# A change to a kernel

A Trainium2 kernel in raw Bass. Each change is traced through the code before it is run; then its result is given, and at the end why.

## The kernel

This version passes the check below. Parts that the changes do not touch are left out, as marked.

~~~python
# ... lines 1 to 3 stand in the diff
from concourse import mybir
P = 128
ALU = mybir.AluOpType
ACT = mybir.ActivationFunctionType
AX = mybir.AxisListType
F32 = mybir.dt.float32
BF16 = mybir.dt.bfloat16
I32 = mybir.dt.int32
LAYERS = 4
# ... lines 13 to 16 left out
SILU = "silu_and_others"
SHIFT_A, SCALE_A, GATE_A, SHIFT_B, SCALE_B, GATE_B = range(6)
class Signals:
    def __init__(self, nc, ctx, prefix):
        self.nc, self.prefix, self.made = nc, prefix, {}
        ctx.callback(self.clear)
    def __getitem__(self, name):
        if name not in self.made:
            self.made[name] = self.nc.alloc_semaphore(name=f"{self.prefix}_{name}")
        return self.made[name]
    def clear(self):
        self.nc.clear_and_free_semaphores(list(self.made.values()))
# ... lines 29 to 32 left out
    core = Core()
    core.nc, core.ctx = nc, ctx
    core.B, core.S, core.D = x_in.shape
    def sb(name, shape, dt=F32):
        return ctx.enter_context(nc.sbuf_tensor(name, shape, dt))
    core.x = sb("x", [P, core.B, core.S])
    core.mod = sb("mod", [P, LAYERS, 6, core.B])
    core.ident = sb("ident", [P, P])
    core.mean_w = sb("mean_w", [P, P])
    core.center_w = sb("center_w", [P, P])
    core.eps = sb("eps", [P, 1])
    return core
def stage_load(core, T):
    nc, B, S = core.nc, core.B, core.S
    TT = B * S // P
    with ExitStack() as ctx:
        sg = Signals(nc, ctx, "ld")
        def sb(name, shape, dt=F32):
            return ctx.enter_context(nc.sbuf_tensor(name, shape, dt))
        xin = sb("xin", [P, TT, P])
        cT = sb("cT", [P, LAYERS, B])
        silu = sb("silu", [P, LAYERS, B])
# ... lines 55 to 59 left out
        ps_x = ctx.enter_context(nc.psum_tensor("ps_x", [P, 2, 4, P], F32))
# ... lines 61 to 64 left out
        block = ctx.enter_context(nc.Block())
        @block.sync
        def _(sp):
            sp.dma_start(xin[:, :, :], T["L0_attn_x"].rearrange("b (t p) d -> p (b t) d", p=P)).then_inc(sg["x_in"], 16)
            for l in range(LAYERS):
                sp.dma_start(wmod[:, l, :], T[f"L{l}_wmod"]).then_inc(sg["w_in"], 16)
        @block.scalar
        def _(act):
            for l in range(LAYERS):
                with nc.allow_non_contiguous_dma("small"):
                    act.dma_start(cT[:, l, :], T[f"L{l}_c"].rearrange("b d -> d b")).then_inc(sg["c_in"], 16)
            act.wait_ge(sg["c_in"], 16 * LAYERS)
            nc.scalar.activation(den[:, :, :], cT[:, :, :], ACT.Exp, scale=-1.0).then_inc(sg["exp"], 1)
        @block.gpsimd
        def _(pool):
            pool.memset(core.ident[:, :], 0.0).then_inc(sg["zero"], 1)
# ... lines 81 to 83 left out
            pool.affine_select(out=core.ident[:, :], in_=core.ident[:, :], compare_op=ALU.not_equal, fill=1.0,
                               base=0, pattern=[[-1, P]], channel_multiplier=1).then_inc(sg["ident"], 1)
            pool.wait_ge(sg["ident"], 1)
            pool.wait_ge(sg["const"], 2)
            pool.tensor_tensor(core.center_w[:, :], core.ident[:, :], core.mean_w[:, :], ALU.subtract).then_inc(sg["const"], 1)
        @block.tensor
        def _(pe):
            pe.wait_ge(sg["ident"], 1)
# ... lines 92 to 98 left out
            pe.wait_ge(sg["silu"], 1)
# ... lines 100 to 111 left out
            nc.vector.tensor_tensor(silu[:, :, :], cT[:, :, :], den[:, :, :], ALU.mult).then_inc(sg["silu"], 1)
# ... lines 113 to 122 left out
            nc.vector.tensor_copy(graw[:, :, 1, :], mods[:, :, GATE_B, :]).then_inc(sg["gate"], 1)
# ... lines 124 to 127 left out
            nc.vector.tensor_scalar(gsign[:, :, :, :], graw[:, :, :, :], 0.0, 2.0, ALU.is_ge, ALU.mult).then_inc(sg["gate"], 1)
            dve.wait_ge(sg["gate"], 2)
            nc.vector.tensor_scalar(gsign[:, :, :, :], gsign[:, :, :, :], -1.0, None, ALU.add).then_inc(sg["gate"], 1)
# ... lines 131 to 134 left out
def stage_store(core, out):
    nc, B, S = core.nc, core.B, core.S
    TT = B * S // P
    groups = TT // 4
    with ExitStack() as ctx:
        sg = Signals(nc, ctx, "st")
        xo = ctx.enter_context(nc.sbuf_tensor("xo", [P, TT, P], F32))
        ps_x = ctx.enter_context(nc.psum_tensor("ps_xo", [P, 2, 4, P], F32))
        x_flat = core.x[:, :, :].rearrange("p b s -> p (b s)")
        dst = out.rearrange("b (t p) d -> p (b t) d", p=P)
        block = ctx.enter_context(nc.Block())
# ... lines 146 to 155 left out
        def _(dve):
            for g in range(groups):
                dve.wait_ge(sg["x_turned"], g + 1)
                nc.vector.tensor_copy(xo[:, 4 * g:4 * g + 4, :], ps_x[:, g % 2, :, :]).then_inc(sg["x_copied"], 1)
        @block.sync
        def _(sp):
            for g in range(groups):
                sp.wait_ge(sg["x_copied"], g + 1)
                sp.dma_start(dst[:, 4 * g:4 * g + 4, :], xo[:, 4 * g:4 * g + 4, :]).then_inc(sg["stored"], 16)
            sp.wait_ge(sg["stored"], 16 * groups)
def wait(eng, sem, value):
    if not isinstance(value, int) or value > 0:
        eng.wait_ge(sem, value)
def pairs(eng, count, body):
    body(0, 0)
    if count > 1:
        body(1, 1)
    if count > 2:
        with eng.Fori(1, count // 2) as i:
            body(2 * i, 0)
            body(2 * i + 1, 1)
class AdaNorm:
    def __init__(self, core, ctx, sg, layer, shift, scale, buffers=None):
        nc = core.nc
        self.core, self.sg, self.layer, self.shift, self.scale = core, sg, layer, shift, scale
        self.items = core.B // 2
        W = self.W = 2 * core.S
# ... lines 183 to 191 left out
        sg, core = self.sg, self.core
# ... lines 193 to 204 left out
        nc, sg, core = self.core.nc, self.sg, self.core
# ... lines 206 to 221 left out
        nc, sg, core = self.core.nc, self.sg, self.core
# ... lines 223 to 233 left out
def add_residual(core, sg, dve, n, tmp, b, layer, gate):
    xb = core.x[:, bass.ds(b, 1), :].rearrange("p b s -> p (b s)")
    return core.nc.vector.scalar_tensor_tensor(out=xb, in0=tmp, scalar=core.mod[:, layer, gate, bass.ds(b, 1)],
                                               in1=xb, op0=ALU.mult, op1=ALU.add)
def items_loop(eng, count, body):
    body(0, 0)
    if count > 1:
        with eng.Fori(1, count) as n:
            body(n, None)
class SmallHeads:
    H, DH = 16, 8
    def __init__(self, core, ctx, sg, name, causal, v_cols):
        nc, S = core.nc, core.S
        self.core, self.sg, self.causal, self.v_cols = core, sg, causal, v_cols
        def sb(n, shape, dt=F32):
            return ctx.enter_context(nc.sbuf_tensor(f"{name}_{n}", shape, dt))
        def psum(n, shape, dt=F32):
            return ctx.enter_context(nc.psum_tensor(f"{name}_{n}", shape, dt))
# ... lines 252 to 272 left out
        sg, nc = self.sg, self.core.nc
# ... lines 274 to 280 left out
    def pe(self, pe, n, j):
        sg, H = self.sg, self.H
# ... lines 283 to 293 left out
        def turn(h):
            pe.wait_ge(sg["exp"], H * n + h + 1)
            wait(pe, sg["probT"], H * n + h - 1)
            for qt, kt in self.blocks:
                last = pe.transpose(self.ps_t[:, h % 2, kt, qt * P:(qt + 1) * P],
                                    self.prob[:, h % 3, qt, kt * P:(kt + 1) * P], self.core.ident[:, :])
            last.then_inc(sg["turned"], 1)
# ... lines 301 to 317 left out
    def dve(self, dve, n, j):
        nc, sg, H = self.core.nc, self.sg, self.H
        def copy(h):
            dve.wait_ge(sg["turned"], H * n + h + 1)
# ... lines 322 to 341 left out
    def act(self, act, n, j):
        nc, sg, H = self.core.nc, self.sg, self.H
        for h in range(H):
            act.wait_ge(sg["max"], H * n + h + 1)
            wait(act, sg["turned"], H * n + h - 2)
# ... lines 347 to 353 left out
    def dve_out(self, dve, n, j, recip, out):
        nc, sg, H = self.core.nc, self.sg, self.H
        dve.wait_ge(sg["exp"], H * (n + 1))
        nc.vector.reciprocal(recip, self.total[:, j, :, :]).then_inc(sg["recip"], 1)
# ... lines 358 to 364 left out
def shape_constants(T):
    f32 = np.float32
    out = {}
    S, DH, H = T["L0_attn_x"].shape[1], 8, 16
# ... lines 369 to 380 left out
    def spread(w, swap, group):
        to = np.zeros(w.shape[:-1] + (4, P), w.dtype)
        for h in range(H):
            src = (h // 4 if group else h) * DH
            for d in range(DH):
                to[..., h // 4, 32 * (h % 4) + d] = w[..., src + (d ^ 1 if swap else d)]
        return to
    twice = lambda low, high: low + np.roll(high, DH, axis=-1)
    wq, bq, wk, bk = (T["L2_attn_" + name] for name in ("Wq", "bq", "Wk", "bk"))
    out["L2_w_q"] = twice(spread(wq, False, False), spread(wq, True, False))
    out["L2_b_q"] = np.ascontiguousarray(twice(spread(bq, False, False), spread(bq, True, False)).T)
    same = lambda v: twice(v, v)
    out["L2_w_k"] = np.stack([same(spread(wk, s == 1, True)) for s in range(2)], 1)
    b = np.stack([same(spread(bk, s == 1, True)).T for s in range(2)], 1)
# ... lines 395 to 407 stand in the diff
    N2 = 2 * T["L0_attn_A_log"].shape[1]
    out["mamba_sel"] = np.repeat(np.eye(N2, dtype=f32)[:, :, None], P, axis=2)
    DIM, WIN = 64, 32
    half = np.arange(0, DIM, 2, dtype=f32)
    inv_freq = (f32(1.0) / f32(10000.0) ** (half / f32(DIM))).astype(f32)
    tok = np.arange(S, dtype=f32)
    ang = (tok[:, None] * inv_freq[None]).astype(f32).astype(np.float64)
    base = ((half + f32(0.4 * DIM)) / f32(1.4 * DIM)).astype(np.float64)
    zoom = base[None] ** ((tok - S // 2) / (WIN // 2)).astype(np.float64)[:, None]
    rope = np.zeros((S, 2, 2, DIM), np.float64)
    for a, m in enumerate((8.0 * zoom, 1.0 / zoom)):
        c, s = np.cos(ang) * m, np.sin(ang) * m
        rope[:, a, 0] = np.concatenate([c, c], 1)
        rope[:, a, 1] = np.concatenate([-s, s], 1)
    out["L1_rope"] = np.ascontiguousarray((2.0 ** LIFT * rope).reshape(2, P, 2, 2, DIM).transpose(1, 0, 2, 3, 4)).astype(f32)
    i, c = (np.arange(P) % WIN)[:, None], np.arange(2 * WIN)[None]
    seen = (c >= i) & (c <= i + WIN)
    mask = np.where(seen, 0.0, -1e30).astype(f32)
    start = np.where(seen & ~((np.arange(P)[:, None] < WIN) & (c < WIN)), 0.0, -1e30).astype(f32)
# ... lines 427 to 432 left out
    FF = T["L1_ffn_W2"].shape[1]
    FT = (FF + P - 1) // P
    LL = qs.shape[0]
    tiles = lambda v: np.pad(v, ((0, 0), (0, FT * P - FF))).reshape(LL, FT, P).transpose(0, 2, 1)
    w2 = np.pad(T["L1_ffn_W2"], ((0, 0), (0, FT * P - FF), (0, 0)))
# ... lines 438 to 456 left out
def stage_binary_ffn(core, T):
    nc, B, S = core.nc, core.B, core.S
    H = T["L3_ffn_w1"].shape[0]
    HT = H // P
    W = 2 * S
    with ExitStack() as ctx:
        sg = Signals(nc, ctx, "bf")
        def sb(name, shape, dt=F32):
            return ctx.enter_context(nc.sbuf_tensor("bf_" + name, shape, dt))
        def psum(name, shape, dt=F32):
            return ctx.enter_context(nc.psum_tensor("bf_" + name, shape, dt))
        ln = AdaNorm(core, ctx, sg, 3, SHIFT_B, SCALE_B)
# ... lines 469 to 474 left out
        hid = sb("hid", [P, 2, HT, W])
        tmp = sb("tmp", [P, 2, W])
        ps_w = psum("ps_w", [P, 2, HT, P])
        ps_h = psum("ps_h", [P, HT, W])
        ps_o = psum("ps_o", [P, 2, W])
        items = B // 2
        block = ctx.enter_context(nc.Block())
        @block.sync
        def _(sp):
            sp.dma_start(raw[:, 0, :, :], T["L3_ffn_w1"].rearrange("(t p) d -> p t d", p=P)).then_inc(sg["w_in"], 16)
            sp.dma_start(raw[:, 1, :, :].rearrange("p t c -> p (t c)"), T["L3_ffn_w2"]).then_inc(sg["w_in"], 16)
            with nc.allow_non_contiguous_dma("biases"):
                sp.dma_start(b1[:, :], T["L3_ffn_b1"].rearrange("(t p) -> p t", p=P)).then_inc(sg["b_in"], 16)
                sp.dma_start(b2[:, :], T["L3_ffn_b2"].rearrange("(p a) -> p a", a=1)).then_inc(sg["b_in"], 16)
        @block.tensor
        def _(pe):
# ... lines 491 to 497 left out
            pe.wait_ge(sg["ln_normed"], items)
            pe.wait_ge(sg["h"], items)
            def item(n, j):
# ... lines 501 to 512 left out
        def _(act):
# ... lines 514 to 521 left out
            def item(n, j):
# ... lines 523 to 531 left out
        def _(dve):
# ... lines 533 to 551 left out
            def item(n, j):
                dve.wait_ge(sg["biased"], n + 1)
                for k in range(2):
                    last = add_residual(core, sg, dve, n, tmp[:, j, k * S:(k + 1) * S], 2 * n + k, 3, GATE_B)
                last.then_inc(sg["added"], 1)
            pairs(dve, items, item)
class Quantizer:
    STEPS = 11
    def __init__(self, core, sb, sg, name, blocks):
        self.nc, self.sg, self.name = core.nc, sg, name
# ... lines 562 to 569 left out
        nc, sg, name = self.nc, self.sg, self.name
# ... lines 571 to 575 left out
        sg, name = self.sg, self.name
# ... lines 577 to 580 left out
    def dve(self, dve, n, src, dst, read=0):
        nc, sg, name, shape = self.nc, self.sg, self.name, [P, self.blocks, 16]
# ... lines 583 to 585 left out
        def done(ins):
            step[0] += 1
            ins.then_inc(sg[name + "_step"], 1)
            dve.wait_ge(sg[name + "_step"], self.STEPS * n + step[0])
# ... lines 590 to 617 left out
def stage_fp4_ffn(core, T):
    nc, B, S = core.nc, core.B, core.S
    I = T["L0_ffn_w_gate"].shape[0]
    IT = (I + P - 1) // P
    IB = I // 16
    DB = P // 16
    rows = [min(P, I - t * P) for t in range(IT)]
    with ExitStack() as ctx:
        sg = Signals(nc, ctx, "fp")
        def sb(name, shape, dt=F32):
            return ctx.enter_context(nc.sbuf_tensor("fp_" + name, shape, dt))
        def psum(name, shape, dt=F32):
            return ctx.enter_context(nc.psum_tensor("fp_" + name, shape, dt))
        ln = AdaNorm(core, ctx, sg, 0, SHIFT_B, SCALE_B)
        WB = 2 * IT * DB + IB
# ... lines 633 to 641 left out
        gate = sb("gate", [P, 2, I])
        hid = sb("hid", [P, 2, I])
        hidq = sb("hidq", [P, 2, I])
        hidT = sb("hidT", [P, IT, S])
        h_fixed = sb("h_fixed", [P, 2, S])
        ps_a = psum("ps_a", [P, 512])
        ps_b = psum("ps_b", [P, 512])
        ps_g = psum("ps_g", [P, 2, 512])
# ... lines 650 to 654 left out
        down = wraw[:, 2 * IT * DB:WB, :].rearrange(flat)
        block = ctx.enter_context(nc.Block())
# ... lines 657 to 672 left out
        def _(pool):
# ... lines 674 to 678 left out
                pool.tensor_copy(h_fixed[:, j, :], ln.h[:, bass.ds(n, 1), :].rearrange("p b s -> p (b s)")).then_inc(sg["h_fixed"], 1)
# ... lines 680 to 685 left out
            def item(n, j, nxt=2):
                if nxt == 2:
                    fixed(n + 2, j)
                if nxt:
                    qx.pool(pool, n + 1)
                qh.pool(pool, n)
            run(pool, first, item)
        @block.tensor
        def _(pe):
# ... lines 695 to 700 left out
            def turn_weights():
                pe.wait_ge(sg["qw_done"], 1)
                m = 0
                for k in range(2):
                    for t in range(IT):
                        wait(pe, sg["wT"], m - 1)
                        src = wraw[:, (k * IT + t) * DB:(k * IT + t + 1) * DB, :].rearrange(flat)
# ... lines 708 to 746 left out
            def item(n, j, nxt=2):
# ... lines 748 to 756 left out
        def _(act):
# ... lines 758 to 762 left out
            def weights():
# ... lines 764 to 773 left out
            def gates(n):
# ... lines 775 to 793 left out
            def item(n, j, nxt=2):
# ... lines 795 to 804 left out
        def _(dve):
# ... lines 806 to 809 left out
            def hidden(n):
                dve.wait_ge(sg["silu"], n + 1)
                wait(dve, sg["qh_sign"], n)
                nc.vector.tensor_tensor(hid[:, :, :], gate[:, :, :], ps_u[:, :, 0:I], ALU.mult).then_inc(sg["hid"], 1)
# ... lines 814 to 817 left out
            def residual(n):
                dve.wait_ge(sg["out"], n + 1)
                add_residual(core, sg, dve, n, ps_o[:, 0:S], n, 0, GATE_B).then_inc(sg["added"], 1)
            def first():
                weights = qw.dve(dve, 0, wraw[:, :, :], wraw[:, :, :])
# ... lines 823 to 831 left out
            def item(n, j, nxt=2):
# ... lines 833 to 843 left out
def stage_gqa_attention(core, T):
    nc, B, S = core.nc, core.B, core.S
    H, DH, R, K, TOP = 16, 8, 4, 32, 16
    PAIRS, GROUPS = H // 2 * B, H // R * B
    ITEM = H // 2
    SLOTS = ITEM * (B + 4)
    with ExitStack() as ctx:
        sg = Signals(nc, ctx, "gq")
        def sb(name, shape, dt=F32):
            return ctx.enter_context(nc.sbuf_tensor("gq_" + name, shape, dt))
        def psum(name, shape, dt=F32):
            return ctx.enter_context(nc.psum_tensor("gq_" + name, shape, dt))
        ln = AdaNorm(core, ctx, sg, 2, SHIFT_A, SCALE_A)
# ... lines 857 to 884 left out
        LOADS = 9
        block = ctx.enter_context(nc.Block())
# ... lines 887 to 1097 left out
        def _(dve):
# ... lines 1099 to 1118 left out
            def maxima(p):
# ... lines 1120 to 1136 left out
            def normalise(G):
# ... lines 1138 to 1141 left out
                turned = ps_x[:, 1, :].rearrange("p (t r c) -> p t r c", t=2, r=R)
# ... lines 1143 to 1149 left out
            def residual(n):
                dve.wait_ge(sg["biased"], n + 1)
                add_residual(core, sg, dve, n, tmp[:, n % 2, :], n, 2, GATE_A).then_inc(sg["added"], 1)
# ... lines 1153 to 1166 left out
def stage_diff_attention(core, T):
    nc, B, S = core.nc, core.B, core.S
    H, DH, R, K = 16, 8, 4, 32
    PAIRS, GROUPS = H // 2 * B, H // R * B
# ... lines 1171 to 1173 left out
        sg = Signals(nc, ctx, "df")
        def sb(name, shape, dt=F32):
            return ctx.enter_context(nc.sbuf_tensor("df_" + name, shape, dt))
        def psum(name, shape, dt=F32):
            return ctx.enter_context(nc.psum_tensor("df_" + name, shape, dt))
        ln = AdaNorm(core, ctx, sg, 1, SHIFT_A, SCALE_A)
# ... lines 1180 to 1209 left out
        LOADS = 8
        block = ctx.enter_context(nc.Block())
# ... lines 1212 to 1222 left out
        def _(pool):
            pool.memset(v[:, :, :, :, :], 0.0).then_inc(sg["v_zero"], 1)
            pool.memset(nmax[:, :, :, :], 0.0).then_inc(sg["blank"], 1)
            pool.wait_ge(sg["v_zero"], 1)
            pool.memset(v[:, :, :, :, DH:DH + 1], 1.0).then_inc(sg["blank"], 1)
# ... lines 1228 to 1480 left out
            def residual(n):
                dve.wait_ge(sg["biased"], n + 1)
                add_residual(core, sg, dve, n, tmp[:, n % 2, :], n, 1, GATE_A).then_inc(sg["added"], 1)
# ... lines 1484 to 1502 left out
    nc, B, S = core.nc, core.B, core.S
# ... lines 1504 to 1506 left out
        sg = Signals(nc, ctx, "ca")
        def sb(name, shape, dt=F32):
            return ctx.enter_context(nc.sbuf_tensor("ca_" + name, shape, dt))
        def psum(name, shape, dt=F32):
            return ctx.enter_context(nc.psum_tensor("ca_" + name, shape, dt))
        ln = AdaNorm(core, ctx, sg, 3, SHIFT_A, SCALE_A)
# ... lines 1513 to 1523 left out
        h_fixed = sb("h_fixed", [P, 2, S])
# ... lines 1525 to 1529 left out
        block = ctx.enter_context(nc.Block())
# ... lines 1531 to 1541 left out
        def _(sp):
            for k, name in enumerate(("L3_attn_w_q", "L3_attn_w_k", "L3_attn_w_v")):
                sp.dma_start(w[:, k, :, :], T[name].rearrange("(t p) i -> p t i", p=P)).then_inc(sg["w_in"], 16)
            sp.dma_start(w[:, 3, :, :], T["L3_w_oT"].rearrange("(t p) i -> p t i", p=P)).then_inc(sg["w_in"], 16)
# ... lines 1546 to 1552 left out
            def item(n, j):
                pool.wait_ge(sg["h"], B // 2)
                wait(pool, sg["scores"], n - 1)
                wait(pool, sg["h_turned"], n - 1)
                pool.tensor_copy(h_fixed[:, j, :], ln.h[:, bass.ds(n, 1), :].rearrange("p b s -> p (b s)")).then_inc(sg["h_fixed"], 1)
# ... lines 1558 to 1581 left out
            def turn(n, j):
                pe.wait_ge(sg["normed"], n + 1)
                wait(pe, sg["probT"], n - 1)
                for m in range(3):
                    last = pe.transpose(ps_t[:, j, m, :], prob[:, j, m, :], core.ident[:, :])
                last.then_inc(sg["turned"], 1)
# ... lines 1588 to 1620 left out
            def exps(n, j):
                act.wait_ge(sg["max"], n + 1)
                nc.scalar.activation(prob[:, j, 0, :], prob[:, j, 0, :], ACT.Exp, bias=nmax[:, j, 0:1], accum_out=total[:, j, 0:1])
                nc.scalar.activation(prob[:, j, 1:3, :], prob[:, j, 1:3, :], ACT.Exp, bias=nmax[:, j, 1:2],
                                     accum_out=total[:, j, 1:2]).then_inc(sg["exp"], 1)
            def turned(n, j):
                act.wait_ge(sg["turned"], n + 1)
                wait(act, sg["mixed"], n - 1)
                act.copy(probT[:, j, :, :], ps_t[:, j, 0:3, :]).then_inc(sg["probT"], 1)
# ... lines 1630 to 1672 left out
            def residual(n, j):
                dve.wait_ge(sg["out"], n + 1)
                add_residual(core, sg, dve, n, ps_c[:, j, 1, :], n, 3, GATE_A).then_inc(sg["added"], 1)
# ... lines 1676 to 1683 left out
def stage_local_transformer(core, T):
    nc, B, S = core.nc, core.B, core.S
    L = T["L1_ffn_Wqkv"].shape[0]
    INNER = T["L1_ffn_Wqkv"].shape[2] // 3
    DH, WIN = 64, 32
    H = INNER // DH
    FF = T["L1_ffn_W2"].shape[1]
    FT = (FF + P - 1) // P
    WINDOWS = S // WIN
    frows = [min(P, FF - t * P) for t in range(FT)]
    with ExitStack() as ctx:
        sg = Signals(nc, ctx, "lt")
        def sb(name, shape, dt=F32):
            return ctx.enter_context(nc.sbuf_tensor("lt_" + name, shape, dt))
        def psum(name, shape, dt=F32):
            return ctx.enter_context(nc.psum_tensor("lt_" + name, shape, dt))
        z = sb("z", [P, 2, WINDOWS, 8, WIN])
        parts = z[:, :, :, :, :].rearrange("p a w i q -> p (a w i q)").rearrange("p (k w) -> p k w", k=8)
        ln = AdaNorm(core, ctx, sg, 1, SHIFT_B, SCALE_B, [parts[:, 0:2, :], parts[:, 2:6, :]])
# ... lines 1703 to 1736 left out
        hid = sb("hid", [P, FT, S])
        ps = psum("ps", [P, 4, 2 * 512])
# ... lines 1739 to 1745 left out
        AT = (A, C, A, C)
        FRONT, FOLD, BACK, AHEAD = 2, 2, 3, 2
        block = ctx.enter_context(nc.Block())
# ... lines 1749 to 1855 left out
                pool.tensor_tensor(qk[:, u, :, :], qk[:, u, :, :], rot[:, u % 2, :, :], ALU.add).then_inc(sg["added"], 1)
# ... lines 1857 to 1880 left out
        def _(pe):
# ... lines 1882 to 1929 left out
            def weigh(m, i, to):
                t, pair = i // 2, i % 2
                for w in (2 * pair, 2 * pair + 1):
                    for k in range(2):
                        r, c = 64 * k, 512 * k + 256 * (w % 2)
                        copy, i_w = window(4 * t + w, k)
# ... lines 1936 to 1952 left out
            def up(n, k, to):
                for t in range(FT):
                    c = FF * (1 - k) + P * t
                    last = pe.matmul(to[0:frows[t], S * t:S * t + S], w_1[:, c:c + frows[t]], xn[:, :], start=True, stop=True)
                last.then_inc(sg["f_up"], 1)
            def down(n):
                pe.wait_ge(sg["ffn_h"], n.n + 1)
                for t in range(FT):
                    last = pe.matmul(Bb[:, 0:S], w_2[0:frows[t], t, :], hid[0:frows[t], t, :], start=(t == 0), stop=(t == FT - 1))
                last.then_inc(sg["f_down"], 1)
# ... lines 1963 to 2045 left out
        def _(act):
# ... lines 2047 to 2067 left out
            def exps(m, t):
                act.wait_ge(sg["s_read"], 2 * m.n + t + 1)
                nc.scalar.activation(prob[:, t, :, :], prob[:, t, :, :], ACT.Exp).then_inc(sg["exp"], 1)
# ... lines 2071 to 2156 left out
        def _(dve):
# ... lines 2158 to 2163 left out
            def rotate(m, u):
                a, t = UNITS[u]
                src = AT[u].rearrange("p (h d) -> p h d", h=H)
# ... lines 2167 to 2209 left out
            def hidden(n):
# ... lines 2211 to 2266 left out
def stage_mamba(core, T):
    nc, B, S = core.nc, core.B, core.S
    C2 = T["L0_attn_conv_b"].shape[0]
    CT = C2 // P
    R = T["L0_attn_W_dt"].shape[0]
    N = T["L0_attn_A_log"].shape[1]
# ... lines 2273 to 2276 left out
    with ExitStack() as ctx:
        sg = Signals(nc, ctx, "mb")
        def sb(name, shape, dt=F32):
            return ctx.enter_context(nc.sbuf_tensor("mb_" + name, shape, dt))
        def psum(name, shape, dt=F32):
            return ctx.enter_context(nc.psum_tensor("mb_" + name, shape, dt))
        ln = AdaNorm(core, ctx, sg, 0, SHIFT_A, SCALE_A)
        w_in = sb("w_in", [P, 4, P])
# ... lines 2285 to 2304 left out
        rows = nc.dram_tensor("mb_rows", [2, N * S], F32).ap()
# ... lines 2306 to 2316 left out
        LOADS = 15
        SOON = 4
        flat = "p a b -> p (a b)"
        block = ctx.enter_context(nc.Block())
        def run(eng, ahead, here, phase, back):
            def item(n, j, more=True):
# ... lines 2323 to 2407 left out
        def _(pe):
# ... lines 2409 to 2413 left out
            def spread(n, j, g):
# ... lines 2415 to 2483 left out
        def _(act):
# ... lines 2485 to 2499 left out
            def phase(n, j, g):
# ... lines 2501 to 2521 left out
                if g == 4:
# ... lines 2523 to 2528 left out
                    nc.scalar.activation(soft[:, :, :], soft[:, :, :], ACT.Exp, scale=-1.0).then_inc(sg["soft_exp"], 1)
                    act.wait_ge(sg["soft_exp"], n + 1)
                    nc.scalar.activation(soft[:, :, :], soft[:, :, :], ACT.Ln, bias=one[:, 0:1]).then_inc(sg["soft_log"], 1)
            def back(n, j, g):
                if g == 1:
                    act.wait_ge(sg["out"], n + 1)
                    wait(act, sg["added"], n - 1)
# ... lines 2536 to 2540 left out
        def _(dve):
# ... lines 2542 to 2544 left out
            dve.wait_ge(sg["w_in"], 16 * LOADS)
            dve.wait_ge(sg["A_exp"], 1)
            nc.vector.tensor_scalar(A[:, :, :], A[:, :, :], -1.0, None, ALU.mult).then_inc(sg["A"], 1)
            def here(n, j, g):
# ... lines 2549 to 2551 left out
                nc.vector.tensor_tensor_scan(state[:, g % 2, :, :, :].rearrange("p a b s -> p (a b s)"),
                                             decay[:, g % 2, :, :, :].rearrange("p a b s -> p (a b s)"),
                                             drive[:, g % 2, :, :, :].rearrange("p a b s -> p (a b s)"), 0.0,
                                             ALU.mult, ALU.add).then_inc(sg["scanned"], 1)
# ... lines 2556 to 2558 left out
                nc.vector.tensor_tensor(read[:, g % 2, :, :, :], state[:, g % 2, :, :, :],
                                        ps_n[:, :, :, :].to_broadcast([P, CT, 2, S]), ALU.mult).then_inc(sg["read"], 1)
            def phase(n, j, g):
                if g == 5:
# ... lines 2563 to 2565 left out
                    for t in range(CT):
                        last = nc.vector.tensor_scalar(dt[:, j, t, :], ps_a[:, t, :], cols[:, 1, t:t + 1], 0.0, ALU.add, ALU.max)
# ... lines 2568 to 2570 left out
                    nc.vector.tensor_tensor(dt[:, j, :, :].rearrange(flat), dt[:, j, :, :].rearrange(flat), soft[:, :, :].rearrange(flat),
                                            ALU.add).then_inc(sg["dt"], 1)
            def back(n, j, g):
# ... lines 2574 to 2578 left out
                                            ALU.mult).then_inc(sg["y_gated"], 1)
                if g == 3:
                    dve.wait_ge(sg["biased"], n + 1)
                    add_residual(core, sg, dve, n, tmp[:, j, :], n, 0, GATE_A).then_inc(sg["added"], 1)
            def idle(n, j, g):
                pass
            run(dve, idle, here, phase, back)
def stage_moe(core, T):
# ... lines 2587 to 2594 stand in the diff
            return ctx.enter_context(nc.sbuf_tensor("mo_" + name, shape, dt))
# ... lines 2596 to 2623 stand in the diff
            sp.dma_start(wr[:, :], T["L2_ffn_router_w"]).then_inc(sg["w_in"], 16)
            sp.dma_start(br[:, 0, :], T["L2_ffn_router_b"].rearrange("(a n) -> a n", a=1).to_broadcast([P, E])).then_inc(sg["w_in"], 16)
# ... lines 2626 to 2750 stand in the diff
    with ExitStack() as ctx:
        core = open_core(nc, ctx, T["L0_attn_x"])
        stage_load(core, T)
        for stage in STAGES:
            stage(core, T)
        stage_store(core, out)
def kernel(**inputs):
    import concourse.bacc as bacc
    from concourse.bass_utils import run_bass_kernel_spmd
    nc = bacc.Bacc("TRN2", target_bir_lowering=False, num_devices=1)
    arrays, T = {}, {}
    given = {name: np.ascontiguousarray(a) for name, a in inputs.items()}
    for name, a in {**given, **shape_constants(given)}.items():
        arrays[f"in_{name}"] = a
        T[name] = nc.dram_tensor(f"in_{name}", a.shape, mybir.dt.from_np(a.dtype), kind="ExternalInput").ap()
    shape = given["L0_attn_x"].shape
    out = nc.dram_tensor("out", shape, F32, kind="ExternalOutput").ap()
# ... lines 2768 to 2770 left out
~~~

## The check

Each version is built for the chip and then run in the instruction-level simulator with its race detector on. The run must end, and the outputs must be finite and agree with the reference within bounds. A version can fail by a data race, a semaphore race, a deadlock, NaN or inf, wrong values, a read of memory that it has not written, or a refusal by the build. The simulator fills memory that was never written with NaN and refuses most reads of bytes that still belong to an earlier tile.

## Change 1, to the kernel above

~~~diff
--- before.py
+++ after.py
@@ -1,3 +1,4 @@
+import itertools
 from contextlib import ExitStack
 import numpy as np
 import concourse.bass as bass
@@ -395,13 +396,13 @@
     b[2 * DH::32, 0] = -1.0
     out["L2_b_k"] = b
     E = T["L2_ffn_router_w"].shape[1]
-    pair = lambda w: w.reshape(w.shape[0] // 2, 2, P, -1).transpose(2, 0, 1, 3).reshape(P, w.shape[0] // 2, P)
+    pair = lambda w: w.reshape(2, w.shape[0] // 2, P, -1).transpose(2, 1, 0, 3).reshape(P, w.shape[0] // 2, P)
     out["L2_w13"] = np.stack([np.concatenate([pair(T[f"L2_ffn_routed_w{k}"]), pair(T[f"L2_ffn_shared_w{k}"])], 1)
                               for k in (1, 3)], 1)
-    w2 = np.concatenate([T["L2_ffn_routed_w2"], T["L2_ffn_shared_w2"]], 0)
-    out["L2_w2"] = np.ascontiguousarray(w2.reshape(-1, P, P).transpose(1, 0, 2))
+    rows = lambda w: w.reshape(2, w.shape[0] // 2, -1, P).transpose(1, 0, 2, 3).reshape(-1, P, P)
+    w2 = np.concatenate([rows(T["L2_ffn_routed_w2"]), rows(T["L2_ffn_shared_w2"])], 0)
+    out["L2_w2"] = np.ascontiguousarray(w2.transpose(1, 0, 2))
     out["moe_rank"] = np.broadcast_to(np.arange(E, 0, -1, dtype=f32), (P, E)).copy()
-    out["moe_spread"] = np.kron(np.eye(E, dtype=f32), np.ones((1, P // 2), f32)).reshape(E, E // 2, P)
     by_tile = lambda v: v.reshape(v.shape[:-1] + (-1, P))
     out["L0_kern"] = np.ascontiguousarray(by_tile(T["L0_attn_conv_k"][:, 0]).transpose(2, 0, 1))
     out["L0_cols"] = np.stack([by_tile(T["L0_attn_" + k]) for k in ("conv_b", "b_dt", "D_ssm")]).transpose(2, 0, 1).copy()
@@ -2587,8 +2588,9 @@
     nc, B, S = core.nc, core.B, core.S
     E = T["L2_ffn_router_w"].shape[1]
     PAIRS = E // 2 + 1
+    GATED = PAIRS - 1
     W = 2 * S
-    TT = W // P
+    GROUPS = 4
     with ExitStack() as ctx:
         sg = Signals(nc, ctx, "mo")
         def sb(name, shape, dt=F32):
@@ -2596,28 +2598,37 @@
         def psum(name, shape, dt=F32):
             return ctx.enter_context(nc.psum_tensor("mo_" + name, shape, dt))
         ln = AdaNorm(core, ctx, sg, 2, SHIFT_B, SCALE_B)
+        items = B // 2
+        EACH = items // GROUPS
+        TT = EACH * W // P
         wr = sb("wr", [P, E])
         br = sb("br", [P, 1, E])
         rank = sb("rank", [P, 1, E])
         w13 = sb("w13", [P, 2, PAIRS, P])
         w2 = sb("w2", [P, PAIRS, P])
-        spread = sb("spread", [E, PAIRS - 1, P])
-        gatesT = sb("gatesT", [E, B * S])
-        h_fixed = sb("h_fixed", [P, 2, W])
-        logit = sb("logit", [P, TT, E])
-        rest = sb("rest", [P, TT, E])
-        cand = sb("cand", [P, TT, E])
-        best = sb("best", [P, 2, TT, E])
-        top = sb("top", [P, 2, TT, 1])
-        ctop = sb("ctop", [P, TT, 1])
-        gate = sb("gate", [P, 2, TT, E])
-        gsum = sb("gsum", [P, TT, 1])
+        gatesT = sb("gatesT", [E, items, W])
+        gate_b = sb("gate_b", [P, 3, GATED, W])
+        rows = nc.dram_tensor("mo_rows", [items, E * W], F32).ap()
+        logit = sb("logit", [P, GROUPS, TT, E])
+        rest = sb("rest", [P, GROUPS, TT, E])
+        cand = sb("cand", [P, GROUPS, TT, E])
+        best = sb("best", [P, GROUPS, 2, TT, E])
+        top = sb("top", [P, GROUPS, 2, TT, 1])
+        ctop = sb("ctop", [P, GROUPS, TT, 1])
+        gate = sb("gate", [P, GROUPS, TT, E])
+        gsum = sb("gsum", [P, GROUPS, TT, 1])
         act1 = sb("act1", [P, 2, W])
-        hid = sb("hid", [P, 2, W])
+        hid = sb("hid", [P, 3, W])
         ps_r = psum("ps_r", [P, 2, W])
-        ps_g = psum("ps_g", [P, 2, W])
+        ps_d = psum("ps_d", [P, 2, W])
         ps_h = psum("ps_h", [P, 2, 2, W])
-        items = B // 2
+        STEPS = PAIRS * items
+        LOADS = 5
+        def weights(q):
+            return (q % PAIRS - 1) % PAIRS
+        def turns(q):
+            item = (q + 3) // PAIRS
+            return (item, item + 1) if (q + 3) % PAIRS == 0 and item % EACH == 0 and EACH <= item < items else ()
         block = ctx.enter_context(nc.Block())
         @block.sync
         def _(sp):
@@ -2626,125 +2637,174 @@
             sp.dma_start(rank[:, 0, :], T["moe_rank"]).then_inc(sg["w_in"], 16)
             sp.dma_start(w13[:, :, :, :], T["L2_w13"]).then_inc(sg["w_in"], 16)
             sp.dma_start(w2[:, :, :], T["L2_w2"]).then_inc(sg["w_in"], 16)
-            sp.dma_start(spread[:, :, :], T["moe_spread"]).then_inc(sg["w_in"], 16)
-        @block.gpsimd
-        def _(pool):
-            def item(n, j):
-                pool.wait_ge(sg["h"], items)
-                wait(pool, sg["logits"], n - 1)
-                pool.tensor_copy(h_fixed[:, j, :], ln.h[:, bass.ds(2 * n, 2), :].rearrange("p b s -> p (b s)")).then_inc(sg["h_fixed"], 1)
-            pairs(pool, items, item)
+            for i in range(items):
+                sp.wait_ge(sg["gateT"], i + 1)
+                sp.dma_start(rows[i:i + 1, :].rearrange("a (x w) -> (a x) w", x=E), gatesT[:, i, :]).then_inc(sg["rows"], 16)
+                sp.wait_ge(sg["rows"], 16 * (i + 1))
+                if i >= 3:
+                    sp.wait_ge(sg["hid"], GATED * (i - 2))
+                for k in range(2):
+                    sp.dma_start(gate_b[64 * k:64 * k + 64, i % 3, :, :].rearrange("p e w -> p (e w)"),
+                                 rows[i:i + 1, k * GATED * W:(k + 1) * GATED * W].to_broadcast([64, GATED * W])).then_inc(sg["gates"], 16)
         @block.tensor
         def _(pe):
             ln.pe(pe)
             pe.wait_ge(sg["ln_normed"], items)
-            pe.wait_ge(sg["w_in"], 16 * 6)
-            def route(n, j):
-                pe.wait_ge(sg["h_fixed"], n + 1)
-                wait(pe, sg["logit_read"], n)
+            pe.wait_ge(sg["w_in"], 16 * LOADS)
+            pe.wait_ge(sg["h"], items)
+            def logits(g):
+                if g >= 2:
+                    pe.wait_ge(sg["logit_read"], g - 1)
+                    pe.wait_ge(sg["gateT"], g - 1)
                 for t in range(TT):
-                    last = pe.matmul(ps_r[:, 0, t * E:(t + 1) * E], h_fixed[:, j, t * P:(t + 1) * P], wr[:, :], start=True, stop=True)
+                    c = g * TT + t
+                    last = pe.matmul(ps_r[:, g % 2, t * E:(t + 1) * E], ln.h[:, c // 2, P * (c % 2):P * (c % 2) + P], wr[:, :],
+                                     start=True, stop=True)
                 last.then_inc(sg["logits"], 1)
-                pe.wait_ge(sg["gate"], n + 1)
-                wait(pe, sg["gateT"], n)
-                for t in range(TT):
-                    last = pe.transpose(ps_r[0:E, 1, t * P:(t + 1) * P], gate[:, j, t, :], core.ident[:, :])
+            def turn(i):
+                pe.wait_ge(sg["gate"], i // EACH + 1)
+                pe.wait_ge(sg["logit_read"], 2 if i < EACH else GROUPS)
+                if i >= 2:
+                    pe.wait_ge(sg["gateT"], i - 1)
+                for t in range(W // P):
+                    last = pe.transpose(ps_r[0:E, i % 2, t * P:(t + 1) * P], gate[:, i // EACH, (i % EACH) * (W // P) + t, :], core.ident[:, :])
                 last.then_inc(sg["gate_turned"], 1)
-            pairs(pe, items, route)
-            pe.wait_ge(sg["gateT"], items)
-            def item(n, j):
-                h2 = ln.h[:, bass.ds(2 * n, 2), :].rearrange("p b s -> p (b s)")
-                def up(e):
-                    wait(pe, sg["hid"], PAIRS * n + e - 1)
-                    for k in range(2):
-                        if k == 1:
-                            wait(pe, sg["hid"], PAIRS * n + e)
-                        last = pe.matmul(ps_h[:, e % 2, k, :], w13[:, k, e, :], h2, start=True, stop=True)
-                    if e < PAIRS - 1:
-                        last = pe.matmul(ps_g[:, 0, :], spread[:, e, :], gatesT[:, bass.ds(W * n, W)], start=True, stop=True)
-                    last.then_inc(sg["up"], 1)
-                def down(e):
-                    pe.wait_ge(sg["hid"], PAIRS * n + e + 1)
-                    if e == 0:
-                        wait(pe, sg["added"], n)
-                    last = pe.matmul(ps_g[:, 1, :], w2[:, e, :], hid[:, e % 2, :], start=(e == 0), stop=(e == PAIRS - 1))
-                    last.then_inc(sg["down"], 1)
-                up(0)
-                for e in range(1, PAIRS):
-                    up(e)
-                    down(e - 1)
-                down(PAIRS - 1)
-            items_loop(pe, items, item)
+            def up(q):
+                i = q // PAIRS
+                if q >= 2:
+                    pe.wait_ge(sg["ungated"], q - 1)
+                for k in range(2):
+                    last = pe.matmul(ps_h[:, q % 2, k, :], w13[:, k, weights(q), :], ln.h[:, 2 * i:2 * i + 2, :].rearrange("p b s -> p (b s)"),
+                                     start=True, stop=True)
+                last.then_inc(sg["up"], 1)
+            def down(q):
+                i, e = divmod(q, PAIRS)
+                if e == 0:
+                    pe.wait_ge(sg["ungated"], q + 1)
+                    if i >= 2:
+                        pe.wait_ge(sg["added"], i - 1)
+                else:
+                    pe.wait_ge(sg["hid"], GATED * i + e)
+                pe.matmul(ps_d[:, i % 2, :], w2[:, weights(q), :], hid[:, q % 3, :], start=(e == 0), stop=(e == PAIRS - 1)).then_inc(sg["down"], 1)
+            logits(0)
+            logits(1)
+            for i in range(EACH):
+                turn(i)
+            logits(2)
+            logits(3)
+            up(0)
+            up(1)
+            for q in range(STEPS):
+                for i in turns(q):
+                    turn(i)
+                if q + 2 < STEPS:
+                    up(q + 2)
+                down(q)
         @block.scalar
         def _(act):
             ln.act(act)
-            def route(n, j):
-                act.wait_ge(sg["shifted"], n + 1)
-                nc.scalar.activation(gate[:, j, :, :], gate[:, j, :, :], ACT.Exp).then_inc(sg["route_exp"], 1)
-                act.wait_ge(sg["gate_turned"], n + 1)
-                act.copy(gatesT[:, bass.ds(W * n, W)], ps_r[0:E, 1, :]).then_inc(sg["gateT"], 1)
-            pairs(act, items, route)
-            def item(n, j):
-                for e in range(PAIRS):
-                    act.wait_ge(sg["up"], PAIRS * n + e + 1)
-                    wait(act, sg["hid"], PAIRS * n + e - 1)
-                    nc.scalar.activation(act1[:, e % 2, :], ps_h[:, e % 2, 0, :], ACT.Silu).then_inc(sg["silu"], 1)
-            items_loop(act, items, item)
+            def exps(g):
+                act.wait_ge(sg["shifted"], g + 1)
+                nc.scalar.activation(gate[:, g, :, :], gate[:, g, :, :], ACT.Exp).then_inc(sg["route_exp"], 1)
+            def turned(i):
+                act.wait_ge(sg["gate_turned"], i + 1)
+                act.copy(gatesT[:, i, :], ps_r[0:E, i % 2, :]).then_inc(sg["gateT"], 1)
+            def silu(q):
+                act.wait_ge(sg["up"], q + 1)
+                if q >= 2:
+                    act.wait_ge(sg["ungated"], q - 1)
+                nc.scalar.activation(act1[:, q % 2, :], ps_h[:, q % 2, 0, :], ACT.Silu).then_inc(sg["silu"], 1)
+            exps(0)
+            for i in range(EACH):
+                turned(i)
+            for g in range(1, GROUPS):
+                exps(g)
+            act.preload_act_table_set(SILU)
+            silu(0)
+            silu(1)
+            for q in range(STEPS):
+                for i in turns(q):
+                    turned(i)
+                if q + 2 < STEPS:
+                    silu(q + 2)
         @block.vector
         def _(dve):
             ln.dve(dve)
-            dve.wait_ge(sg["w_in"], 16 * 6)
-            def route(n, j):
-                steps = 10
-                def done(ins, k):
+            dve.wait_ge(sg["w_in"], 16 * LOADS)
+            def maxima(g):
+                dve.wait_ge(sg["logits"], g + 1)
+                ps = ps_r[:, g % 2, 0:TT * E].rearrange("p (t e) -> p t e", e=E)
+                nc.vector.tensor_tensor(logit[:, g, :, :], ps, br[:, :, :].to_broadcast([P, TT, E]), ALU.add).then_inc(sg["logit_read"], 1)
+                dve.wait_ge(sg["logit_read"], g + 1)
+                nc.vector.tensor_reduce(top[:, g, 0, :, 0], logit[:, g, :, :], AX.X, ALU.max).then_inc(sg["top"], 1)
+                dve.wait_ge(sg["top"], g + 1)
+                nc.vector.tensor_tensor(gate[:, g, :, :], logit[:, g, :, :], top[:, g, 0, :, :].to_broadcast([P, TT, E]),
+                                        ALU.subtract).then_inc(sg["shifted"], 1)
+            def choose(g):
+                steps = 14
+                made = 0
+                def done(ins):
+                    nonlocal made
+                    made += 1
                     ins.then_inc(sg["route"], 1)
-                    dve.wait_ge(sg["route"], steps * n + k)
-                dve.wait_ge(sg["logits"], n + 1)
-                ps = ps_r[:, 0, 0:TT * E].rearrange("p (t e) -> p t e", e=E)
-                nc.vector.tensor_tensor(logit[:, :, :], ps, br[:, :, :].to_broadcast([P, TT, E]), ALU.add).then_inc(sg["logit_read"], 1)
-                dve.wait_ge(sg["logit_read"], n + 1)
+                    return steps * g + made
+                def after(value):
+                    dve.wait_ge(sg["route"], value)
                 for k, src in enumerate((logit, rest)):
-                    done(nc.vector.tensor_reduce(top[:, k, :, 0], src[:, :, :], AX.X, ALU.max), 4 * k + 1 + k)
-                    done(nc.vector.tensor_tensor(cand[:, :, :], src[:, :, :], top[:, k, :, :].to_broadcast([P, TT, E]), ALU.is_equal), 4 * k + 2 + k)
-                    done(nc.vector.tensor_tensor(cand[:, :, :], cand[:, :, :], rank[:, :, :].to_broadcast([P, TT, E]), ALU.mult), 4 * k + 3 + k)
-                    done(nc.vector.tensor_reduce(ctop[:, :, 0], cand[:, :, :], AX.X, ALU.max), 4 * k + 4 + k)
+                    if k == 1:
+                        after(done(nc.vector.tensor_reduce(top[:, g, 1, :, 0], src[:, g, :, :], AX.X, ALU.max)))
+                        yield
+                    after(done(nc.vector.tensor_tensor(cand[:, g, :, :], src[:, g, :, :], top[:, g, k, :, :].to_broadcast([P, TT, E]), ALU.is_equal)))
+                    yield
+                    after(done(nc.vector.tensor_tensor(cand[:, g, :, :], cand[:, g, :, :], rank[:, :, :].to_broadcast([P, TT, E]), ALU.mult)))
+                    yield
+                    after(done(nc.vector.tensor_reduce(ctop[:, g, :, 0], cand[:, g, :, :], AX.X, ALU.max)))
+                    yield
+                    after(done(nc.vector.tensor_tensor(best[:, g, k, :, :], cand[:, g, :, :], ctop[:, g, :, :].to_broadcast([P, TT, E]), ALU.is_equal)))
+                    yield
                     if k == 0:
-                        nc.vector.tensor_tensor(best[:, 0, :, :], cand[:, :, :], ctop[:, :, :].to_broadcast([P, TT, E]), ALU.is_equal).then_inc(sg["best"], 1)
-                        dve.wait_ge(sg["best"], 2 * n + 1)
-                        done(nc.vector.scalar_tensor_tensor(out=rest[:, :, :].rearrange("p t e -> p (t e)"),
-                                                            in0=best[:, 0, :, :].rearrange("p t e -> p (t e)"), scalar=-1e30,
-                                                            in1=logit[:, :, :].rearrange("p t e -> p (t e)"), op0=ALU.mult,
-                                                            op1=ALU.add), 5)
-                    else:
-                        done(nc.vector.tensor_tensor(best[:, 1, :, :], cand[:, :, :], ctop[:, :, :].to_broadcast([P, TT, E]), ALU.is_equal), 10)
-                nc.vector.tensor_tensor(best[:, 0, :, :], best[:, 0, :, :], best[:, 1, :, :], ALU.add).then_inc(sg["best"], 1)
-                wait(dve, sg["gate_turned"], n - 1)
-                nc.vector.tensor_tensor(gate[:, j, :, :], logit[:, :, :], top[:, 0, :, :].to_broadcast([P, TT, E]), ALU.subtract).then_inc(sg["shifted"], 1)
-                dve.wait_ge(sg["best"], 2 * n + 2)
-                dve.wait_ge(sg["route_exp"], n + 1)
-                nc.vector.tensor_tensor(gate[:, j, :, :], gate[:, j, :, :], best[:, 0, :, :], ALU.mult).then_inc(sg["gated"], 1)
-                dve.wait_ge(sg["gated"], 3 * n + 1)
-                nc.vector.tensor_reduce(gsum[:, :, 0], gate[:, j, :, :], AX.X, ALU.add).then_inc(sg["gated"], 1)
-                dve.wait_ge(sg["gated"], 3 * n + 2)
-                nc.vector.reciprocal(gsum[:, :, :], gsum[:, :, :]).then_inc(sg["gated"], 1)
-                dve.wait_ge(sg["gated"], 3 * n + 3)
-                nc.vector.tensor_tensor(gate[:, j, :, :], gate[:, j, :, :], gsum[:, :, :].to_broadcast([P, TT, E]), ALU.mult).then_inc(sg["gate"], 1)
-            pairs(dve, items, route)
-            def item(n, j):
-                for e in range(PAIRS):
-                    dve.wait_ge(sg["silu"], PAIRS * n + e + 1)
-                    wait(dve, sg["down"], PAIRS * n + e - 1)
-                    up = nc.vector.tensor_tensor(hid[:, e % 2, :], act1[:, e % 2, :], ps_h[:, e % 2, 1, :], ALU.mult)
-                    if e < PAIRS - 1:
-                        up.then_inc(sg["ungated"], 1)
-                        dve.wait_ge(sg["ungated"], (PAIRS - 1) * n + e + 1)
-                        up = nc.vector.tensor_tensor(hid[:, e % 2, :], hid[:, e % 2, :], ps_g[:, 0, :], ALU.mult)
-                    up.then_inc(sg["hid"], 1)
-                dve.wait_ge(sg["down"], PAIRS * (n + 1))
+                        after(done(nc.vector.scalar_tensor_tensor(out=rest[:, g, :, :].rearrange("p t e -> p (t e)"),
+                                                                  in0=best[:, g, 0, :, :].rearrange("p t e -> p (t e)"), scalar=-1e30,
+                                                                  in1=logit[:, g, :, :].rearrange("p t e -> p (t e)"), op0=ALU.mult, op1=ALU.add)))
+                        yield
+                after(done(nc.vector.tensor_tensor(best[:, g, 0, :, :], best[:, g, 0, :, :], best[:, g, 1, :, :], ALU.add)))
+                yield
+                dve.wait_ge(sg["route_exp"], g + 1)
+                after(done(nc.vector.tensor_tensor(gate[:, g, :, :], gate[:, g, :, :], best[:, g, 0, :, :], ALU.mult)))
+                yield
+                after(done(nc.vector.tensor_reduce(gsum[:, g, :, 0], gate[:, g, :, :], AX.X, ALU.add)))
+                yield
+                after(done(nc.vector.reciprocal(gsum[:, g, :, :], gsum[:, g, :, :])))
+                yield
+                nc.vector.tensor_tensor(gate[:, g, :, :], gate[:, g, :, :], gsum[:, g, :, :].to_broadcast([P, TT, E]), ALU.mult).then_inc(sg["gate"], 1)
+            def residual(i):
+                dve.wait_ge(sg["down"], PAIRS * (i + 1))
                 for k in range(2):
-                    last = add_residual(core, sg, dve, n, ps_g[:, 1, k * S:(k + 1) * S], 2 * n + k, 2, GATE_B)
+                    last = add_residual(core, sg, dve, i, ps_d[:, i % 2, k * S:(k + 1) * S], 2 * i + k, 2, GATE_B)
                 last.then_inc(sg["added"], 1)
-            items_loop(dve, items, item)
+            def hidden(q):
+                i, e = divmod(q, PAIRS)
+                dve.wait_ge(sg["silu"], q + 1)
+                if q >= 3:
+                    dve.wait_ge(sg["down"], q - 2)
+                nc.vector.tensor_tensor(hid[:, q % 3, :], act1[:, q % 2, :], ps_h[:, q % 2, 1, :], ALU.mult).then_inc(sg["ungated"], 1)
+                if e > 0:
+                    dve.wait_ge(sg["ungated"], q + 1)
+                    dve.wait_ge(sg["gates"], 32 * (i + 1))
+                    nc.vector.tensor_tensor(hid[:, q % 3, :], hid[:, q % 3, :], gate_b[:, i % 3, weights(q), :], ALU.mult).then_inc(sg["hid"], 1)
+            maxima(0)
+            for _ in choose(0):
+                pass
+            for g in range(1, GROUPS):
+                maxima(g)
+            choices = itertools.chain(*(choose(g) for g in range(1, GROUPS)))
+            for q in range(STEPS):
+                hidden(q)
+                if q % PAIRS == 1 and q > PAIRS:
+                    residual(q // PAIRS - 1)
+                for _ in range(3):
+                    next(choices, None)
+            residual(items - 1)
 STAGES = (stage_mamba, stage_fp4_ffn, stage_diff_attention, stage_local_transformer,
           stage_gqa_attention, stage_moe, stage_causal_attention, stage_binary_ffn)
 def build_program(nc, T, out):
~~~

### Trace

1. Hunks in diff order.
 - `import itertools`.
 - `shape_constants`: `pair` and `rows` regroup experts, and `moe_spread` goes.
 - Sizes: `GATED`, `GROUPS`, `EACH`, and `TT` per group.
 - Buffers: `gatesT` becomes [E, items, W]. `gate_b`, three slots, and DRAM `mo_rows` are new. Router tiles gain a group axis, `hid` has three slots, and `ps_d` replaces `ps_g`.
 - Sync: loads drop to 5, with a `rows`/`gates` DMA loop added. The gpsimd body and `h_fixed` go.
 - PE, ACT and DVE are unrolled over `q`, with `turns`, `weights` and `choose`.

2. Sizes. The rope reshape `(2, P, ...)` gives S = 256, so W = 512. The removed `moe_spread` gives hidden width 64. B and E are not printed. `turns` returns two items, which fits EACH = 2, so B = 16 and items = 8 are used below. E = 8 is used for numbers, giving PAIRS = 5, GATED = 4, STEPS = 40 and TT = 8.

3. Do weights and gates pair the same experts? `pair` gives [P, E/2, 2, 64], so pair e holds experts e and e+4. The new w2 `rows` puts the 64 rows of expert e above those of e+4. The broadcast sends `rows` columns `k * GATED * W` onward to partitions 64k..64k+63, so slot e holds gates e and e+4. `weights(q)` is 4 (shared) at e = 0 and e-1 afterwards; only e > 0 is gated. The maps agree.

4. PSUM. `ps_r`, `ps_d` and `ps_h` take 2+2+4 banks, as the old three did. Each `[P, W]` fp32 slice is exactly one 2 KiB bank. `gate_b` takes 24 KiB and `gatesT` 16 KiB per partition, while `spread` and `h_fixed` leave. No total can be formed because the `AdaNorm` buffers are omitted, but the growth is modest beside 208 KiB.

5. Loads. `wr`, `br`, `rank`, `w13` and `w2` make five, and PE and DVE wait for 80. The removed pool body held `h >= items`; PE now has `pe.wait_ge(sg["h"], items)`. Its reads of `ln.h` are static.

6. Router banks. `logits(0)` and `logits(1)` fill banks 0 and 1. `turn(0)` and `turn(1)` wait for `logit_read >= 2`. `logits(2)` waits `gateT >= 1` and `logits(3)` waits `gateT >= 2`, so ACT has emptied the bank. `turn(2)` waits `logit_read >= 4`, and `turn(4)` waits `gateT >= 3`. Every bank is handed over.

7. Can the opening stall? DVE runs `maxima(0)` and then `choose(0)`, which needs `route_exp` 1. ACT's `exps(0)` needs only `shifted` 1. `maxima(1)` then supplies `logit_read` 2, letting `turn(0)` go. `maxima(2)` needs `logits(2)`, which needs only `turned(0)`. No cycle appears.

8. `choose` count. k = 0 makes 5 steps, k = 1 makes 5, the add makes 1, and three gate steps follow: 14, equal to `steps`. The last multiply of group 1 issues at `next` 15, during q = 4. PE asks for it in `turns(7)`. Group 2 ends at `next` 29, q = 9, and is asked for at q = 17. Group 3 ends at 43, q = 14, before q = 27.

9. Hidden pipeline. `up(q)` waits `ungated >= q-1`; that increment follows `hidden(q-2)`, whose start waited for `silu(q-2)`, so both readers of `ps_h` are done. `silu(q)` uses the same wait for `act1`. `hidden(q)` waits `down >= q-2`, freeing slot q % 3. For e > 0, `down` waits `hid >= 4i + e`, the exact count. For e = 0 it waits `ungated >= q+1`. The in-place second multiply waits `ungated >= q+1`.

10. Residual. At q = 6, `residual(0)` waits `down >= 5`. PE reaches `down(4)` after `up(6)`, which needs `hidden(4)`. `down(10)` waits `added >= 1`, supplied at q = 6. The final `residual(7)` waits for 40. `ps_d` banks alternate safely.

11. The DRAM trip. `rows` DMA i starts after `gateT >= i+1`, and Sync waits `rows >= 16 * (i + 1)` before starting another on that semaphore. Only one `rows` transfer is outstanding, so that count is unambiguous and the broadcast reads landed data. Reuse of `gate_b` slot i % 3 waits `hid >= 4(i-2)`; at i = 3 that is item 0 finished.

12. Is the `gates` count equally unambiguous? Each i issues two DMAs with `.then_inc(sg["gates"], 16)`, and DVE waits `32 * (i + 1)`. Sync never waits on `gates`. For i = 0, pair 0 is issued. For i = 1, Sync waits `gateT >= 2` and `rows >= 32`, then issues pair 1. Neither condition needs all of pair 0 to have landed: `turn(1)` and `turned(1)` precede the expert loop, and the `rows` DMA, of E = 8 rows, runs on only 8 of the 16 engines, so its count says nothing of the other 8.

13. Is there an indirect order through `hid`? That wait begins at i = 3 and names item 0. It comes after pair 1 is in flight, so it cannot separate pairs 0 and 1. Pair 1 can be outstanding while DVE stands at `gates >= 32` in `hidden(1)`.

14. Does sharing Sync's queue order them? The Trainium skill's DMA page says completion is not FIFO per issuing engine. It also says two in-flight DMAs sharing a semaphore can let a later one's increments fill an earlier wait. Here 32 may be made of k = 0 of item 0 plus k = 0 of item 1, with partitions 64..127 of `gate_b` slot 0 still unwritten. The wait at 32 can be met by different increments.

15. Later trips. Item 1's wait for 64 has the same weakness: `turned(2)` on ACT follows `silu(8)`, which needs only `ungated >= 7`. DVE increments that before its own `gates >= 64` wait at q = 6. Pair 2 may therefore join the count too.

16. Contrast inside the file. The load stages wait for the full total, and `stage_binary_ffn` uses separate `w_in` and `b_in` for separate arrivals. `gates` is a partial wait on a shared DMA semaphore with later DMAs outstanding.

17. Weighing. Expert pairing, banks, step counts and progress close. The one open place is the wait for `32 * (i + 1)` on `gates`. It is first met at `hidden(1)`, and the missing order is structural. The resulting read of `gate_b` would be a data race only as a consequence, so a semaphore race is the forecast. The remaining doubt is whether the detector counts same-queue DMAs as ordered.

Verdict before the run: it fails with a semaphore race (chance of passing: 39 in 100).

### Result

The version failed with a semaphore race.

~~~text
SemaphoreRace: DVE (I-21728) waits for semaphore $103 mo_gates >= 32, which can be met by SP (I-21040) (incremented it to 16), SP (I-21041) (incremented it to 32) and also by SP (I-21045) (incremented it to 48), SP (I-21046) (incremented it to 64): on hardware the wait may pass after either.
~~~

## Trying a fix

Steps 12 to 14 found it: DVE's `mo_gates >= 32` means SP's I-21040 and I-21041, but I-21045 and I-21046, item 1's pair, can fill it. Each `gate_b` slot needs its own count; the `hid` wait already orders slot reuse, so broadcasts stay overlapped.

~~~diff
--- before.py
+++ after.py
@@ -2646,5 +2646,5 @@
                 for k in range(2):
                     sp.dma_start(gate_b[64 * k:64 * k + 64, i % 3, :, :].rearrange("p e w -> p (e w)"),
-                                 rows[i:i + 1, k * GATED * W:(k + 1) * GATED * W].to_broadcast([64, GATED * W])).then_inc(sg["gates"], 16)
+                                 rows[i:i + 1, k * GATED * W:(k + 1) * GATED * W].to_broadcast([64, GATED * W])).then_inc(sg[f"gates{i % 3}"], 16)
         @block.tensor
         def _(pe):
@@ -2791,5 +2791,5 @@
                 if e > 0:
                     dve.wait_ge(sg["ungated"], q + 1)
-                    dve.wait_ge(sg["gates"], 32 * (i + 1))
+                    dve.wait_ge(sg[f"gates{i % 3}"], 32 * (i // 3 + 1))
                     nc.vector.tensor_tensor(hid[:, q % 3, :], hid[:, q % 3, :], gate_b[:, i % 3, weights(q), :], ALU.mult).then_inc(sg["hid"], 1)
             maxima(0)
~~~

Each slot's count now receives only its own pair. Pair `i` is issued after `hid >= GATED * (i - 2)`, which follows every DVE wait for item `i - 3`, so its increments come after those waits. The value `32 * (i // 3 + 1)` counts all pairs that slot has received. Two more semaphores are allocated, and nothing else moves. The main risk is a fault later in the run that the stop at 32 hid. Chance of passing: 86 in 100.

The patched version passed the check.

The pass confirms that one count per `gate_b` slot ends the semaphore race and that the check finds no second fault behind it; the patched version was not run on a chip. It cures the fault: increment and wait rotate together, and Sync gains no wait, so with the assumed sizes two items' broadcasts may still be outstanding, as before. The price is two more semaphores. The two hunks were tested only together.

## Why change 1 failed

A partial count on a semaphore shared by DMAs in flight does not say which DMA has landed; the Trainium skill's DMA page gives the rule. Before the change no DMA carried gates: PE spread them by matmul into `ps_g` and signalled through `up`. On a chip the multiply could read part of `gate_b` slot 0 before it lands, which harms the result (not run).

The trace in hindsight. Steps 12 to 14 decided it. Step 14's example counts whole DMAs; each one's 16 increments come from engines that finish independently, so on a chip the missing part would be what a slower engine has yet to write. Step 15 is false: "Pair 2 may therefore join the count too". Pair 2 needs `gateT` 3, hence `turn(2)`, which PE issues after `down(6)`. That matmul waits for `hid` 5, produced by the multiply behind the wait for 64, so pair 2 is held back there.

With the assumed sizes the next weak wait is item 2's, for 96: `turned(3)` follows `turned(2)`, and pair 3 needs only `hid` 4. The waits of items 4 and 6 are weak in the same way. The patched version covers them all, since each slot has its own count.

Step 17's doubt is settled: the detector does not take the shared Sync queue as ordering these completions.

To carry over. When a change streams several DMA rounds through one semaphore with partial waits, check for each wait value that every later increment is ordered after that wait, or after the increments that it counts; rotating buffer slots alone does not give that order. One semaphore per slot gives it when its reuse follows the old consumer, and so does a wait for each round before the next is issued, as Sync does on `rows`.
